# A change to a kernel

A Trainium2 kernel in raw Bass. Each change is traced through the code before it is run; then its result is given, and at the end why.

## The inputs

The reference program's inputs, by name, type and shape:

~~~text
r_dense_features: float32 [512, 128]
ids: int32 [512, 26]
tbl_0: float32 [1250, 128]
tbl_1: float32 [1000, 128]
tbl_2: float32 [1250, 128]
tbl_3: float32 [1250, 128]
tbl_4: float32 [12500, 128]
tbl_5: float32 [1250, 128]
tbl_6: float32 [125000, 128]
tbl_7: float32 [1000, 128]
tbl_8: float32 [12500, 128]
tbl_9: float32 [1250, 128]
tbl_10: float32 [1250, 128]
tbl_11: float32 [1250, 128]
tbl_12: float32 [12500, 128]
tbl_13: float32 [1000, 128]
tbl_14: float32 [12500, 128]
tbl_15: float32 [12500, 128]
tbl_16: float32 [1000, 128]
tbl_17: float32 [12500, 128]
tbl_18: float32 [1250, 128]
tbl_19: float32 [1000, 128]
tbl_20: float32 [1250, 128]
tbl_21: float32 [1000, 128]
tbl_22: float32 [12500, 128]
tbl_23: float32 [1000, 128]
tbl_24: float32 [1250, 128]
tbl_25: float32 [1000, 128]
W_top1: float32 [607, 512]
b_top1: float32 [512]
W_top2: float32 [512, 256]
b_top2: float32 [256]
W_top3: float32 [256, 1]
~~~

## The kernel

This version passes the check below. Parts that the changes do not touch are left out, as marked.

~~~python
from contextlib import ExitStack
import numpy as np
import concourse.bass as bass
from concourse import mybir
F32 = mybir.dt.float32
F32R = mybir.dt.float32r
I32 = mybir.dt.int32
I16 = mybir.dt.int16
ALU = mybir.AluOpType
ACT = mybir.ActivationFunctionType
TABLES = 26
FEATURES = TABLES + 1
SLOTS = 32
COLUMNS = 14
PAIR_PARTS = 4
HOT_GROUPS = ((1,), (2, 3), (7, 13), (16, 19), (21, 23), (25,), (0,))
GROUP_PARTS = (8, 10, 8, 8, 8, 8, 10)
LATE = 256
HOT = tuple(i for group in HOT_GROUPS for i in group)
HOT_PARTS = tuple(parts for group, parts in zip(HOT_GROUPS, GROUP_PARTS) for i in group)
GATHERED = tuple(i for i in range(TABLES) if i not in HOT)
PIECE_PARTS = 4
def group_cuts(g):
    if g == 0:
        return ((0, 2), (2, 4), (6, 2))
    return tuple((c, min(PIECE_PARTS, GROUP_PARTS[g] - c)) for c in range(0, GROUP_PARTS[g], PIECE_PARTS))
PIECES_HOT = [(g, t, c, count) for g in range(len(HOT_GROUPS)) for c, count in group_cuts(g) for t in range(len(HOT_GROUPS[g]))]
PARTS = [(g, c) for g in range(len(HOT_GROUPS)) for c in range(GROUP_PARTS[g])]
UNIT, BLOCK = 32, 64
TOGETHER = 4
UNITS_PER_TILE = 4
GROUPS = 3
SINGLE = len(GATHERED) - GROUPS * TOGETHER
PASSES = 1 + UNITS_PER_TILE
GATHERS = 1 + SINGLE + UNITS_PER_TILE * GROUPS
TURN_BEHIND = {(1, 4): 0, (1, 9): 1, (2, 3): 2, (2, 7): 3, (3, 3): 4, (3, 7): 5, (4, 3): 6, (4, 7): 7, (5, 7): 8}
LOW_BEHIND = ((0, 1), (0, 3), (0, 5), (0, 6), (0, 7), (1, 0), (1, 2), (1, 4), (1, 5), (1, 7), (1, 9), (2, 0), (2, 2), (2, 5), (2, 7), (3, 0), (3, 2), (3, 5), (3, 7), (4, 0), (4, 2), (4, 5), (4, 7), (5, 1), (5, 4), (5, 7))
WARM = (4, 3)
FEATURE_OF = (0, *(1 + i for i in HOT), *(1 + i for i in GATHERED))
def pair_places():
    for k in range(4):
        for g in range(SLOTS):
            for i in range(PAIR_PARTS):
                c = 4 * i + k
                if g >= FEATURES or c >= COLUMNS:
                    yield 32 * k + g, i, None, False
                elif c + 1 <= g <= c + 13:
                    yield 32 * k + g, i, (c, g), False
                elif c + COLUMNS < FEATURES and g != c + COLUMNS:
                    yield 32 * k + g, i, (min(g, c + COLUMNS), max(g, c + COLUMNS)), True
                else:
                    yield 32 * k + g, i, None, False
FREE_ROWS = ((27, 5, 0, 4), (59, 5, 0, 4), (91, 5, 0, 3), (64, 64, 3, 1), (123, 5, 0, 3))
def dense_places():
    return [(p, i) for row, rows, part, parts in FREE_ROWS for i in range(part, part + parts) for p in range(row, row + rows)]
def pieces():
    whole = [(n * BLOCK, BLOCK) for n in range(7)]
    return whole + [(7 * BLOCK, UNIT), (7 * BLOCK + UNIT, UNIT)]
PIECES = pieces()
def sample_order():
    return [first + (2 * h + a) * (size // 4) + q for first, size in PIECES for q in range(size // 4) for a in range(2) for h in range(2)]
def pieces_through(sample):
    return sum(first + count <= sample for first, count in PIECES)
def pass_of(u):
    return PASSES * (u // UNITS_PER_TILE) + 1 + u % UNITS_PER_TILE
def dlrm_program(nc, ids, gathered_tables, hot_ids, hot_tables, dense_t, dense_f, w_pairs, w_dense, w2, columns, last_rows, late_rows, y):
    dim, batch = dense_f.shape
    P = 128
    tiles, units, blocks = batch // P, batch // UNIT, batch // BLOCK
    tile_blocks, quads = P // BLOCK, BLOCK // 4
# ... lines 71 to 73 left out
    piece_ring, ids_ring, rows_ring, hot_ring = 8, 3, 9, 8
# ... lines 75 to 77 left out
    with ExitStack() as ctx:
        def sbuf(name, shape, dt=F32):
            return ctx.enter_context(nc.sbuf_tensor(name, shape, dt))
        def psum(name, shape):
            return ctx.enter_context(nc.psum_tensor(name, shape, F32))
        def sem(name):
            return ctx.enter_context(nc.semaphore(name))
        ids_sb = sbuf("ids_sb", [P, tiles + 1, GATHERS], I32)
        row_at = sbuf("row_at", [P, tiles, GATHERS], I32)
# ... lines 87 to 89 left out
        pairs = sbuf("pairs", [P, 2, 2, PAIR_PARTS, P])
# ... lines 91 to 104 left out
        hot_ids_sb = sbuf("hot_ids_sb", [P, ids_ring, 2, batch], I16)
        table_sb = sbuf("table_sb", [P, piece_ring, PIECE_PARTS * dim])
        table_hi = sbuf("table_hi", [P, piece_ring, PIECE_PARTS * dim], F32R)
        table_lo = sbuf("table_lo", [P, piece_ring, PIECE_PARTS * dim], F32R)
        one_hot = sbuf("one_hot", [P, hot_ring, 2, batch], F32R)
        turn_ps = psum("turn_ps", [P, 2, 512])
        gram_ps = psum("gram_ps", [P, 2, quads, 2 * SLOTS])
        layer1_ps = psum("layer1_ps", [P, 512])
        layer2_ps = psum("layer2_ps", [P, 512])
        first_ids_in, ids_in, dense_in, rows_found = sem("first_ids_in"), sem("ids_in"), sem("dense_in"), sem("rows_found")
        hot_ids_in = [sem(f"hot_ids_in{g}") for g in range(n_groups)]
        piece_in = [sem(f"piece_in{q}") for q in range(n_pieces)]
        weights_in, pair_weights_in, dense_weights_in = sem("weights_in"), sem("pair_weights_in"), sem("dense_weights_in")
        w_summed, w_joined = sem("w_summed"), sem("w_joined")
        slots_zeroed, pairs_zeroed = sem("slots_zeroed"), sem("pairs_zeroed")
        ones_made = sem("ones_made")
        ident_zeroed, ident_made, row_ids_made = sem("ident_zeroed"), sem("ident_made"), sem("row_ids_made")
        hi_made, hi_banked, lo_made, one_hot_made = sem("hi_made"), sem("hi_banked"), sem("lo_made"), sem("one_hot_made")
        part_used, hot_placed = sem("part_used"), sem("hot_placed")
        dense_joined = [sem(f"dense_joined{t}") for t in range(tiles)]
        rows_in = [sem(f"rows_in{p}") for p in range(passes)]
        last_rows_in = sem("last_rows_in")
# ... lines 127 to 135 left out
        def samples_of(p):
            t, h = p // PASSES, p % PASSES - 1
            return (t * P, P) if h < 0 else (t * P + h * UNIT, UNIT)
        def early(p):
            return p // PASSES * P < LATE
        def gathers_of(p):
            return SINGLE + early(p) if p % PASSES == 0 else GROUPS
        def tables_of(p):
            return SINGLE + early(p) if p % PASSES == 0 else GROUPS * TOGETHER
        def pass_columns(p):
            first, size = samples_of(p)
            at = first_gathered - early(p) if size == P else first_gathered + SINGLE
            return features_t[:, first // 2:(first + size) // 2, at:at + tables_of(p), :]
        def turned_pass(p):
            first, size = samples_of(p)
            return turn_ps[:, p % 2, 0:tables_of(p) * size].rearrange("p (s b two) -> p b s two", two=2, b=size // 2)
        last_turned = turn_ps[:, passes % 2, 0:UNIT * TOGETHER]
        def pair_block(n, j, k):
            count = len(range(k, COLUMNS, 4))
            first, size = PIECES[n]
            nq = size // 4
            b = first % P + nq * j
            at = FEATURES * (j % 2)
            src = gram_ps[32 * j:32 * j + FEATURES, (n + 1) % 2, 0:nq, at:at + 2 * COLUMNS].rearrange("p q (h c) -> p h c q", h=2)
            return pairs[32 * k:32 * k + FEATURES, first // P % 2, :, 0:count, b:b + nq], src[:, :, k:k + 4 * (count - 1) + 1:4, :]
        def quadrants_of_act(n):
            return (0,) if n == 7 else (0, 1)
        def hot_bank(g, t):
            return gram_ps[:, g % 2, t * quads // 2:(t + 1) * quads // 2, :].rearrange("p q c -> p (q c)")
        hi_banks = [layer1_ps[:, :], layer2_ps[:, :]]
        def row_id(g, c):
            return row_ids[:, int(GROUP_PARTS[g] == max(GROUP_PARTS)), c:c + 1]
        def first_sample(g):
            return LATE if g == n_groups - 1 else 0
        def tables_through(g):
            return sum(len(group) for group in HOT_GROUPS[:g + 1])
        def hot_table(g, t):
            return tables_through(g) - len(HOT_GROUPS[g]) + t
        def parts_through(g, c):
            return PARTS.index((g, c)) + 1
        def piece_uses(q):
            g, t, first, count = PIECES_HOT[q]
            return parts_through(g, first + count - 1)
        def pieces_of(g):
            return [q for q, piece in enumerate(PIECES_HOT) if piece[0] == g]
        def piece_columns(of, q, c=None):
            g, t, first, count = PIECES_HOT[q]
            span = slice(0, count * dim) if c is None else slice((c - first) * dim, (c - first + 1) * dim)
            return of[:, q % piece_ring, span]
        def piece_with(g, t, c):
            return [q for q, (pg, pt, first, count) in enumerate(PIECES_HOT) if (pg, pt) == (g, t) and first <= c < first + count][0]
        def one_hot_at(g, c):
            return one_hot[:, PARTS.index((g, c)) % hot_ring, :, :]
        layer1_at = [layer1_ps[:, m * P:(m + 1) * P] for m in range(n1)]
        layer2_at = [layer2_ps[:, h * hidden2:(h + 1) * hidden2] for h in range(2)]
        spare = gram_ps[:, 0, quads // 2:quads // 2 + 2, :].rearrange("p q c -> p (q c)")
        last_layer1_at = [layer1_ps[:, 0:P], turn_ps[:, 0, 0:P], turn_ps[:, 1, 0:P], spare]
        y_rows_at = layer1_ps[0:tiles, P:2 * P]
        def piece_in_memory(q):
            g, t, first, count = PIECES_HOT[q]
            at = (sum(HOT_PARTS[:hot_table(g, t)]) + first) * dim
            return hot_tables[:, at:at + count * dim]
        with nc.Block() as block:
            @block.sync
            def _(sp):
                def load_hot_ids(g):
                    first, size = hot_table(g, 0), len(HOT_GROUPS[g])
                    if g >= ids_ring:
                        sp.wait_ge(one_hot_made, parts_through(g - ids_ring, GROUP_PARTS[g - ids_ring] - 1))
                    sp.dma_start(hot_ids_sb[:, g % ids_ring, 0:size, first_sample(g):], hot_ids[:, first:first + size, first_sample(g):]).then_inc(hot_ids_in[g], 16)
                def load_piece(q):
                    if q >= piece_ring:
                        sp.wait_ge(lo_made, q - piece_ring + 1)
                    sp.dma_start(piece_columns(table_sb, q), piece_in_memory(q)).then_inc(piece_in[q], 16)
                sp.dma_start(ids_sb[:, 0:2, :], ids[:, 0:2, :]).then_inc(first_ids_in, 16)
                for q in pieces_of(0):
                    load_piece(q)
                for g in range(1, n_groups):
                    load_hot_ids(g)
                    for q in pieces_of(g):
                        load_piece(q)
                    if g == 1:
                        sp.dma_start(ids_sb[:, 2:, :], ids[:, 2:, :]).then_inc(ids_in, 16)
                    if g == 3:
                        sp.dma_start(w_dense_sb[:, :, :], w_dense).then_inc(dense_weights_in, 16)
                        sp.dma_start(dense_sb[:, :], dense_f).then_inc(dense_in, 16)
                        sp.dma_start(w_pairs_sb[:, :, :], w_pairs).then_inc(pair_weights_in, 16)
                sp.dma_start(w2_sb[:, :, :], w2.rearrange("(c p) n -> p c n", p=P)).then_inc(weights_in, 16)
                sp.dma_start(last_rows_sb[:, :, :], last_rows.broadcast_to([P, 2, hidden2])).then_inc(weights_in, 16)
                sp.dma_start(b1_sb[:, :], columns).then_inc(weights_in, 16)
                sp.dma_start(late_sb[:, :], late_rows).then_inc(weights_in, 16)
                def join_dense(t):
                    at = 0
                    for row, rows_, part, parts in FREE_ROWS:
                        sp.dma_start(pairs[row:row + rows_, t % 2, 0, part:part + parts, :],
                                     dense_t[at:at + rows_ * parts, t * P:(t + 1) * P].rearrange("(i r) b -> r i b", i=parts)
                                     ).then_inc(dense_joined[t], 16)
                        at += rows_ * parts
                sp.wait_ge(w_summed, 1)
                sp.wait_ge(pair_weights_in, 16)
                for d, (p, i) in enumerate(dense_places()[:dim]):
                    if d == 0 or dense_places()[d - 1] != (p - 1, i):
                        run = 1
                        while d + run < dim and dense_places()[d + run] == (p + run, i):
                            run += 1
                        sp.dma_start(w_pairs_sb[p:p + run, i, :], w_dense_sb[d:d + run, 0, :]).then_inc(w_joined, 16)
                sp.wait_ge(pairs_zeroed, 1)
                join_dense(0)
                join_dense(1)
                for t in range(tiles - 2):
                    sp.wait_ge(layer1_done, (t + 1) * n1)
                    join_dense(t + 2)
                sp.wait_ge(y_copied, 1)
                sp.dma_start(y.rearrange("(t p) o -> t (p o)", p=P), y_rows[:, :]).then_inc(y_stored, 16)
                sp.wait_ge(y_stored, 16)
            @block.gpsimd
            def _(pool):
                nc.gpsimd.memset(ident[:, :], 0.0).then_inc(ident_zeroed, 1)
                for kind, parts in enumerate((min(GROUP_PARTS), max(GROUP_PARTS))):
                    nc.gpsimd.iota(row_ids[:, kind, 0:parts], pattern=[[1, parts]], base=0, channel_multiplier=parts,
                                   allow_small_or_imprecise_dtypes=True).then_inc(row_ids_made, 1)
                pool.wait_ge(ident_zeroed, 1)
                nc.gpsimd.affine_select(out=ident[:, :], in_=ident[:, :], compare_op=ALU.not_equal, fill=1.0,
                                        base=0, pattern=[[-1, P]], channel_multiplier=1).then_inc(ident_made, 1)
                nc.gpsimd.memset(features_t[:, batch // 4:, FEATURES:SLOTS, :], 0.0).then_inc(slots_zeroed, 1)
                nc.gpsimd.memset(pairs[:, :, 1, :, :], 0.0).then_inc(pairs_zeroed, 1)
                for t in range(tiles):
                    pool.wait_ge(rows_found, 1 + min(t, 1))
                    for h in range(PASSES):
                        p = PASSES * t + h
                        if p >= rows_ring:
                            pool.wait_ge(turned, p - rows_ring + 1)
                        for m in range(gathers_of(p)):
                            at = m + (not early(p)) if h == 0 else 1 + SINGLE + (h - 1) * GROUPS + m
                            pool.indirect_dma_start(rows[:, p % rows_ring, m, :], None, gathered_tables,
                                                    bass.IndirectOffsetOnAxis(ap=row_at[:, t, at:at + 1], axis=0)
                                                    ).then_inc(last_rows_in if t == tiles - 1 and at == GATHERS - 1
                                                               else rows_in[p], 16)
            @block.scalar
            def _(act):
                act.dma_start(hot_ids_sb[:, 0, 0:1, :], hot_ids[:, 0:1, :]).then_inc(hot_ids_in[0], 16)
                def place_pass(p):
                    act.wait_ge(turned, p + 1)
                    act.copy(pass_columns(p), turned_pass(p)).then_inc(placed, 1)
                def place_last_pass():
                    p, most = passes - 1, TOGETHER * (GROUPS - 1)
                    act.wait_ge(turned, p + 1)
                    act.copy(pass_columns(p)[:, :, 0:most, :], turned_pass(p)[:, :, 0:most, :]).then_inc(placed, 1)
                    act.wait_ge(turned, p + 2)
                    act.copy(pass_columns(p)[:, :, most:, :], last_turned.rearrange("p (s b two) -> p b s two", two=2, s=TOGETHER)).then_inc(placed, 1)
                def split(these):
                    for q in these:
                        act.wait_ge(piece_in[q], 16)
                        if q >= piece_ring:
                            act.wait_ge(part_used, piece_uses(q - piece_ring))
                        nc.scalar.activation(piece_columns(table_hi, q), piece_columns(table_sb, q), ACT.Copy).then_inc(hi_made, 1)
                    for q in these:
                        if q >= 2:
                            act.wait_ge(lo_made, q - 1)
                        act.wait_ge(hi_made, q + 1)
                        nc.scalar.activation(hi_banks[q % 2][:, 0:PIECES_HOT[q][3] * dim], piece_columns(table_hi, q).bitcast(F32),
                                             ACT.Copy).then_inc(hi_banked, 1)
                def place_hot(g):
                    act.wait_ge(part_used, parts_through(g, GROUP_PARTS[g] - 1))
                    first = first_sample(g)
                    for t in range(len(HOT_GROUPS[g])):
                        act.copy(features_t[:, first // 2:batch // 2, 1 + hot_table(g, t), :],
                                 hot_bank(g, t)[:, first:batch].rearrange("p (b two) -> p b two", two=2)).then_inc(hot_placed, 1)
                turn_in = {place: p for place, p in TURN_BEHIND.items()}
                for q in pieces_of(0):
                    split([q])
                split(pieces_of(1)[0:2])
                split(pieces_of(1)[2:4])
                place_hot(0)
                split(pieces_of(1)[4:])
                split(pieces_of(2)[:2])
                place_pass(turn_in[1, 4])
                split(pieces_of(2)[2:])
                place_pass(turn_in[1, 9])
                split(pieces_of(3)[:2])
# ... lines 316 to 320 left out
                place_hot(2)
                split(pieces_of(4)[2:])
                place_pass(turn_in[3, 3])
                split(pieces_of(5))
                place_pass(turn_in[3, 7])
                place_hot(3)
                split(pieces_of(6)[:1])
                place_pass(turn_in[4, 3])
                split(pieces_of(6)[1:])
                place_pass(turn_in[4, 7])
                place_hot(4)
                place_hot(5)
                place_pass(turn_in[5, 7])
                place_hot(6)
                def pairs_of_act(n, quadrants=(0, 1)):
                    act.wait_ge(gram_done, n + 1)
                    for j in quadrants:
                        for k in range(4):
                            last = act.copy(*pair_block(n, j, k))
                    if j == quadrants_of_act(n)[-1]:
                        last.then_inc(pairs_act, 1)
                def layer1_relu(t, at):
                    if t >= 1:
                        act.wait_ge(layer2_done, t)
                    for m in range(n1):
                        if t < tiles - 1:
                            act.wait_ge(layer1_done, (t + 1) * n1)
                        else:
                            act.wait_ge(layer1_done, t * n1 + m + 1)
                        nc.scalar.activation(hidden1_t[:, m, :], at[m], ACT.Relu, bias=b1_sb[:, m:m + 1]).then_inc(layer1_out, 1)
                act.wait_ge(weights_in, 16 * n_other_loads)
                act.wait_ge(pairs_zeroed, 1)
                pairs_of_act(0)
                place_pass(pass_of(7))
                pairs_of_act(1)
                place_pass(PASSES * 2)
                pairs_of_act(2)
# ... lines 358 to 362 left out
                place_pass(pass_of(10))
                place_pass(pass_of(11))
                layer1_relu(1, layer1_at)
                pairs_of_act(5)
                place_pass(PASSES * 3)
                place_pass(pass_of(12))
                place_pass(pass_of(13))
                pairs_of_act(6, (0,))
                place_pass(pass_of(14))
                pairs_of_act(6, (1,))
                layer1_relu(2, layer1_at)
                pairs_of_act(7, (0,))
                place_last_pass()
                pairs_of_act(8)
                layer1_relu(tiles - 1, last_layer1_at)
                act.wait_ge(y_turned, 1)
                act.copy(y_rows[:, :], y_rows_at).then_inc(y_copied, 1)
            @block.vector
            def _(dve):
                nc.vector.memset(features_t[:, 0:batch // 4, FEATURES:SLOTS, :], 0.0).then_inc(slots_zeroed, 1)
                nc.vector.memset(ones[:, :], 1.0).then_inc(ones_made, 1)
                dve.wait_ge(first_ids_in, 16)
                nc.vector.tensor_tensor(row_at[:, 0, :], ids_sb[:, 1, :], ids_sb[:, 0, :], ALU.add).then_inc(rows_found, 1)
                dve.wait_ge(row_ids_made, 2)
                def find_other_rows():
                    dve.wait_ge(ids_in, 16)
                    starts = ids_sb[:, 0:1, :].broadcast_to([P, tiles - 1, GATHERS])
                    nc.vector.tensor_tensor(row_at[:, 1:, :], ids_sb[:, 2:, :], starts, ALU.add).then_inc(rows_found, 1)
                def low_part(q):
                    dve.wait_ge(hi_banked, q + 1)
                    if q >= piece_ring:
                        dve.wait_ge(part_used, piece_uses(q - piece_ring))
                    nc.vector.tensor_tensor(piece_columns(table_lo, q), piece_columns(table_sb, q),
                                            hi_banks[q % 2][:, 0:PIECES_HOT[q][3] * dim], ALU.subtract).then_inc(lo_made, 1)
                def one_hot_part(g, c):
                    size = len(HOT_GROUPS[g])
                    if c == 0:
                        dve.wait_ge(hot_ids_in[g], 16)
                    if parts_through(g, c) > hot_ring:
                        dve.wait_ge(part_used, parts_through(g, c) - hot_ring)
                    nc.vector.tensor_scalar(one_hot_at(g, c)[:, 0:size, first_sample(g):], hot_ids_sb[:, g % ids_ring, 0:size, first_sample(g):], row_id(g, c),
                                            None, ALU.is_equal).then_inc(one_hot_made, 1)
                def sum_dense_weights():
                    dve.wait_ge(dense_weights_in, 16)
                    nc.vector.tensor_tensor(w_dense_sb[:, 0, :], w_dense_sb[:, 0, :], w_dense_sb[:, 1, :], ALU.add).then_inc(w_summed, 1)
                for g in range(n_groups):
                    for c in range(GROUP_PARTS[g]):
                        one_hot_part(g, c)
                        if (g, c) in LOW_BEHIND:
                            low_part(LOW_BEHIND.index((g, c)))
                        if (g, c) == (1, 8):
                            find_other_rows()
                        if (g, c) == (4, 1):
                            sum_dense_weights()
                dve.wait_ge(dense_in, 16)
                nc.vector.tensor_copy(features_t[:, :, 0, :], dense_sb[:, :].rearrange("p (b two) -> p b two", two=2)).then_inc(dense_placed, 1)
                def pairs_of_dve(n):
                    dve.wait_ge(gram_done, n + 1)
                    for j in [j for j in range(4) if j not in quadrants_of_act(n)]:
                        for k in range(4):
                            last = nc.vector.tensor_copy(*pair_block(n, j, k))
                    last.then_inc(pairs_dve, 1)
                def fold(n):
                    dve.wait_ge(pairs_act, n + 1)
                    dve.wait_ge(pairs_dve, n + 1)
                    first, size = PIECES[n]
                    dve.wait_ge(dense_joined[first // P], 16 * len(FREE_ROWS))
                    b = first % P
                    both = pairs[:, first // P % 2, :, :, b:b + size]
                    late = late_sb[:, :].rearrange("p (i o) -> p i o", o=1).broadcast_to([P, PAIR_PARTS, size])
                    nc.vector.copy_predicated(both[:, 0], late, both[:, 1]).then_inc(folded, 1)
                def score(t):
                    dve.wait_ge(layer2_done, t + 1)
                    biased = layer2_at[t % 2]
                    if t < tiles - 1:
                        nc.vector.tensor_tensor(biased2[:, :], layer2_at[t % 2], last_rows_sb[:, 0, :], ALU.add).then_inc(layer2_biased, 1)
                        dve.wait_ge(layer2_biased, t + 1)
                        biased = biased2[:, :]
                    nc.vector.scalar_tensor_tensor(weighed2[:, t % 2, :], biased, 0.0, last_rows_sb[:, 1, :], ALU.max, ALU.mult,
                                                   accum_out=y_columns[:, t:t + 1]).then_inc(y_out, 1)
                dve.wait_ge(weights_in, 16 * n_other_loads)
                dve.wait_ge(pairs_zeroed, 1)
                pairs_of_dve(0)
                pairs_of_dve(1)
                fold(0)
# ... lines 448 to 456 left out
                fold(5)
                score(1)
                pairs_of_dve(6)
                pairs_of_dve(7)
                fold(6)
                fold(7)
                pairs_of_dve(8)
                fold(8)
# ... lines 465 to 467 left out
            def _(pe):
                def turn_pass(p):
                    if p >= 2:
                        pe.wait_ge(placed, p - 1)
                    pe.wait_ge(rows_in[p], 16 * gathers_of(p))
                    for m in range(gathers_of(p)):
                        last = nc.tensor.transpose(turn_ps[:, p % 2, m * P:(m + 1) * P], rows[:, p % rows_ring, m, :], ident[:, :])
                    last.then_inc(turned, 1)
                def turn_last_pass():
                    p = passes - 1
                    pe.wait_ge(placed, p - 1)
                    pe.wait_ge(rows_in[p], 16 * (GROUPS - 1))
                    for m in range(GROUPS - 1):
                        last = nc.tensor.transpose(turn_ps[:, p % 2, m * P:(m + 1) * P], rows[:, p % rows_ring, m, :], ident[:, :])
                    last.then_inc(turned, 1)
                    pe.wait_ge(placed, p)
                    pe.wait_ge(last_rows_in, 16)
                    nc.tensor.transpose(last_turned, rows[:, p % rows_ring, GROUPS - 1, :], ident[:, :]).then_inc(turned, 1)
                def products(n):
                    first, size = PIECES[n]
                    if n < 2:
                        pe.wait_ge(slots_zeroed, 2)
                        pe.wait_ge(dense_placed, 1)
                        pe.wait_ge(hot_placed, n_hot - 1 + n)
                    pe.wait_ge(placed, pass_of((first + size) // UNIT - 1) + 1 + (first + size == batch))
                    if n >= 2:
                        pe.wait_ge(pairs_act, n - 1)
                        pe.wait_ge(pairs_dve, n - 1)
                    for q in range(size // 4):
                        for h in range(2):
                            two = first // 2 + 2 * q
                            last = nc.tensor.matmul(gram_ps[64 * h:64 * h + SLOTS + FEATURES, (n + 1) % 2, q, 0:2 * FEATURES],
                                                    features_t[:, two:two + 2, :, h].rearrange("p a s -> p (a s)")[:, 0:SLOTS + FEATURES],
                                                    features_t[:, two:two + 2, 0:FEATURES, h], start=True, stop=True)
                    last.then_inc(gram_done, 1)
                def layer1_pairs(t, m, at):
                    pe.wait_ge(folded, pieces_through((t + 1) * P))
                    for i in range(PAIR_PARTS):
                        last = nc.tensor.matmul(at[m], w_pairs_sb[:, i, m * P:(m + 1) * P], pairs[:, t % 2, 0, i, :],
                                                start=(i == 0), stop=(i == PAIR_PARTS - 1))
                    last.then_inc(layer1_done, 1)
                def layer1(t, parts):
                    if t >= 1:
                        pe.wait_ge(layer1_out, t * n1)
                    for m in parts:
                        layer1_pairs(t, m, layer1_at)
                def layer2(t):
                    if t >= 1:
                        pe.wait_ge(layer2_biased, t)
                    for i in range(n1):
                        if t == tiles - 1:
                            pe.wait_ge(layer1_out, t * n1 + i + 1)
                        elif i == 0:
                            pe.wait_ge(layer1_out, (t + 1) * n1)
                        last = nc.tensor.matmul(layer2_at[t % 2], hidden1_t[:, i, :], w2_sb[:, i, :],
                                                start=(i == 0 and t < tiles - 1), stop=(i == n1 - 1))
                    last.then_inc(layer2_done, 1)
                def last_bias():
                    pe.wait_ge(layer2_biased, tiles - 1)
                    pe.wait_ge(weights_in, 16 * n_other_loads)
                    pe.wait_ge(ones_made, 1)
                    nc.tensor.matmul(layer2_at[(tiles - 1) % 2], ones[:, :], last_rows_sb[0:1, 0, :], start=True, stop=False)
                pe.wait_ge(ident_made, 1)
                for copies in WARM:
                    idents = ident[:, :].rearrange("p (o c) -> p o c", o=1).broadcast_to([P, copies, P])
                    nc.tensor.matmul(turn_ps[:, 1, 0:copies * P], ident[:, :], idents, start=True, stop=True)
                for g, c in PARTS:
                    if c == 0 and g >= 2:
                        pe.wait_ge(hot_placed, tables_through(g - 2))
                    pe.wait_ge(one_hot_made, parts_through(g, c))
                    for t in range(len(HOT_GROUPS[g])):
                        q = piece_with(g, t, c)
                        if c == PIECES_HOT[q][2]:
                            pe.wait_ge(hi_made, q + 1)
                            pe.wait_ge(lo_made, q + 1)
                        nc.tensor.matmul(hot_bank(g, t)[:, first_sample(g):], piece_columns(table_hi, q, c), one_hot_at(g, c)[:, t, first_sample(g):],
                                         start=(c == 0), stop=False)
                        last = nc.tensor.matmul(hot_bank(g, t)[:, first_sample(g):], piece_columns(table_lo, q, c), one_hot_at(g, c)[:, t, first_sample(g):],
                                                start=False, stop=(c == GROUP_PARTS[g] - 1))
                    last.then_inc(part_used, 1)
                    if (g, c) in TURN_BEHIND:
                        turn_pass(TURN_BEHIND[g, c])
                products(0)
                products(1)
                turn_pass(pass_of(7))
                products(2)
                turn_pass(PASSES * 2)
                products(3)
                turn_pass(pass_of(8))
                turn_pass(pass_of(9))
                pe.wait_ge(w_joined, 16 * n_w_runs)
                layer1(0, (0, 1, 2, 3))
                products(4)
                layer2(0)
                turn_pass(pass_of(10))
                turn_pass(pass_of(11))
                layer1(1, (0, 1, 2, 3))
                products(5)
                layer2(1)
                turn_pass(PASSES * 3)
                turn_pass(pass_of(12))
                layer1(2, (0, 1))
                turn_pass(pass_of(13))
                layer1(2, (2,))
                products(6)
                turn_pass(pass_of(14))
                layer1(2, (3,))
                products(7)
                turn_last_pass()
                products(8)
# ... lines 578 to 581 left out
                layer2(tiles - 1)
                pe.wait_ge(y_out, tiles)
                nc.tensor.transpose(y_rows_at, y_columns[:, :], ident[:, :]).then_inc(y_turned, 1)
def kernel(**inputs):
    import numpy as _np
# ... lines 587 to 591 left out
    def give(name, a):
        a = _np.ascontiguousarray(a)
        arrays[f"in_{name}"] = a
        return nc.dram_tensor(f"in_{name}", a.shape, _mybir.dt.from_np(a.dtype), kind="ExternalInput").ap()
    w1 = _np.asarray(inputs["W_top1"])
    dim = inputs["r_dense_features"].shape[1]
# ... lines 598 to 623 left out
    single_starts = _np.tile(starts[None, :1 + SINGLE], (128, 1))
    unit_starts = _np.tile(_np.repeat(starts[1 + SINGLE:].reshape(GROUPS, TOGETHER).T, UNIT, axis=0), UNITS_PER_TILE)
# ... lines 626 to 646 left out
    y = nc.dram_tensor("y", (inputs["ids"].shape[0], 1), _mybir.dt.float32, kind="ExternalOutput").ap()
# ... lines 648 to 651 left out
~~~

## The check

Each version is built for the chip and then run in the instruction-level simulator with its race detector on. The run must end, and the outputs must be finite and agree with the reference within bounds. A version can fail by a data race, a semaphore race, a deadlock, NaN or inf, wrong values, a read of memory that it has not written, or a refusal by the build. The simulator fills memory that was never written with NaN and refuses most reads of bytes that still belong to an earlier tile.

## Change 1, to the kernel above

~~~diff
--- before.py
+++ after.py
@@ -13,8 +13,8 @@
 SLOTS = 32
 COLUMNS = 14
 PAIR_PARTS = 4
-HOT_GROUPS = ((1,), (2, 3), (7, 13), (16, 19), (21, 23), (25,), (0,))
-GROUP_PARTS = (8, 10, 8, 8, 8, 8, 10)
+HOT_GROUPS = ((1, 7), (2, 3), (13, 16), (19, 21), (23, 25), (0,))
+GROUP_PARTS = (8, 10, 8, 8, 8, 10)
 LATE = 256
 HOT = tuple(i for group in HOT_GROUPS for i in group)
 HOT_PARTS = tuple(parts for group, parts in zip(HOT_GROUPS, GROUP_PARTS) for i in group)
@@ -22,7 +22,7 @@
 PIECE_PARTS = 4
 def group_cuts(g):
     if g == 0:
-        return ((0, 2), (2, 4), (6, 2))
+        return ((0, 2), (2, 2), (4, 4))
     return tuple((c, min(PIECE_PARTS, GROUP_PARTS[g] - c)) for c in range(0, GROUP_PARTS[g], PIECE_PARTS))
 PIECES_HOT = [(g, t, c, count) for g in range(len(HOT_GROUPS)) for c, count in group_cuts(g) for t in range(len(HOT_GROUPS[g]))]
 PARTS = [(g, c) for g in range(len(HOT_GROUPS)) for c in range(GROUP_PARTS[g])]
@@ -33,8 +33,9 @@
 SINGLE = len(GATHERED) - GROUPS * TOGETHER
 PASSES = 1 + UNITS_PER_TILE
 GATHERS = 1 + SINGLE + UNITS_PER_TILE * GROUPS
-TURN_BEHIND = {(1, 4): 0, (1, 9): 1, (2, 3): 2, (2, 7): 3, (3, 3): 4, (3, 7): 5, (4, 3): 6, (4, 7): 7, (5, 7): 8}
-LOW_BEHIND = ((0, 1), (0, 3), (0, 5), (0, 6), (0, 7), (1, 0), (1, 2), (1, 4), (1, 5), (1, 7), (1, 9), (2, 0), (2, 2), (2, 5), (2, 7), (3, 0), (3, 2), (3, 5), (3, 7), (4, 0), (4, 2), (4, 5), (4, 7), (5, 1), (5, 4), (5, 7))
+TURN_BEHIND = {(1, 1): 0, (1, 5): 1, (1, 9): 2, (2, 3): 3, (2, 7): 4, (3, 3): 5, (3, 7): 6, (4, 3): 7, (4, 7): 8, (5, 9): 9}
+LOW_BEHIND = ((0, 1), (0, 1), (0, 2), (0, 2), (0, 4), (0, 4), (0, 7), (1, 0), (1, 2), (1, 3), (1, 4), (1, 6), (1, 7), (1, 8), (2, 0), (2, 2), (2, 5), (2, 7), (3, 0), (3, 2), (3, 5), (3, 7), (4, 0), (4, 2), (4, 5), (4, 7), (5, 3))
+DIRECT = 4
 WARM = (4, 3)
 FEATURE_OF = (0, *(1 + i for i in HOT), *(1 + i for i in GATHERED))
 def pair_places():
@@ -112,6 +113,7 @@
         layer1_ps = psum("layer1_ps", [P, 512])
         layer2_ps = psum("layer2_ps", [P, 512])
         first_ids_in, ids_in, dense_in, rows_found = sem("first_ids_in"), sem("ids_in"), sem("dense_in"), sem("rows_found")
+        second_hot_ids_in = sem("second_hot_ids_in")
         hot_ids_in = [sem(f"hot_ids_in{g}") for g in range(n_groups)]
         piece_in = [sem(f"piece_in{q}") for q in range(n_pieces)]
         weights_in, pair_weights_in, dense_weights_in = sem("weights_in"), sem("pair_weights_in"), sem("dense_weights_in")
@@ -120,6 +122,7 @@
         ones_made = sem("ones_made")
         ident_zeroed, ident_made, row_ids_made = sem("ident_zeroed"), sem("ident_made"), sem("row_ids_made")
         hi_made, hi_banked, lo_made, one_hot_made = sem("hi_made"), sem("hi_banked"), sem("lo_made"), sem("one_hot_made")
+        first_one_hot_made = sem("first_one_hot_made")
         part_used, hot_placed = sem("part_used"), sem("hot_placed")
         dense_joined = [sem(f"dense_joined{t}") for t in range(tiles)]
         rows_in = [sem(f"rows_in{p}") for p in range(passes)]
@@ -156,7 +159,7 @@
             nq = size // 4
             b = first % P + nq * j
             at = FEATURES * (j % 2)
-            src = gram_ps[32 * j:32 * j + FEATURES, (n + 1) % 2, 0:nq, at:at + 2 * COLUMNS].rearrange("p q (h c) -> p h c q", h=2)
+            src = gram_ps[32 * j:32 * j + FEATURES, n % 2, 0:nq, at:at + 2 * COLUMNS].rearrange("p q (h c) -> p h c q", h=2)
             return pairs[32 * k:32 * k + FEATURES, first // P % 2, :, 0:count, b:b + nq], src[:, :, k:k + 4 * (count - 1) + 1:4, :]
         def quadrants_of_act(n):
             return (0,) if n == 7 else (0, 1)
@@ -188,7 +191,7 @@
             return one_hot[:, PARTS.index((g, c)) % hot_ring, :, :]
         layer1_at = [layer1_ps[:, m * P:(m + 1) * P] for m in range(n1)]
         layer2_at = [layer2_ps[:, h * hidden2:(h + 1) * hidden2] for h in range(2)]
-        spare = gram_ps[:, 0, quads // 2:quads // 2 + 2, :].rearrange("p q c -> p (q c)")
+        spare = gram_ps[:, 1, quads // 2:quads // 2 + 2, :].rearrange("p q c -> p (q c)")
         last_layer1_at = [layer1_ps[:, 0:P], turn_ps[:, 0, 0:P], turn_ps[:, 1, 0:P], spare]
         y_rows_at = layer1_ps[0:tiles, P:2 * P]
         def piece_in_memory(q):
@@ -239,7 +242,7 @@
                         while d + run < dim and dense_places()[d + run] == (p + run, i):
                             run += 1
                         sp.dma_start(w_pairs_sb[p:p + run, i, :], w_dense_sb[d:d + run, 0, :]).then_inc(w_joined, 16)
-                sp.wait_ge(pairs_zeroed, 1)
+                sp.wait_ge(pairs_zeroed, 2)
                 join_dense(0)
                 join_dense(1)
                 for t in range(tiles - 2):
@@ -258,22 +261,31 @@
                 nc.gpsimd.affine_select(out=ident[:, :], in_=ident[:, :], compare_op=ALU.not_equal, fill=1.0,
                                         base=0, pattern=[[-1, P]], channel_multiplier=1).then_inc(ident_made, 1)
                 nc.gpsimd.memset(features_t[:, batch // 4:, FEATURES:SLOTS, :], 0.0).then_inc(slots_zeroed, 1)
-                nc.gpsimd.memset(pairs[:, :, 1, :, :], 0.0).then_inc(pairs_zeroed, 1)
+                nc.gpsimd.memset(pairs[:, 1, 1, :, :], 0.0).then_inc(pairs_zeroed, 1)
                 for t in range(tiles):
-                    pool.wait_ge(rows_found, 1 + min(t, 1))
+                    if t > 0:
+                        pool.wait_ge(rows_found, 2)
                     for h in range(PASSES):
                         p = PASSES * t + h
                         if p >= rows_ring:
                             pool.wait_ge(turned, p - rows_ring + 1)
                         for m in range(gathers_of(p)):
                             at = m + (not early(p)) if h == 0 else 1 + SINGLE + (h - 1) * GROUPS + m
+                            if (p, m) == (0, 0):
+                                pool.wait_ge(first_ids_in, 16)
+                                found = ids_sb[:, 1, 0:1]
+                            else:
+                                if (p, m) == (0, 1):
+                                    pool.wait_ge(rows_found, 1)
+                                found = row_at[:, t, at:at + 1]
                             pool.indirect_dma_start(rows[:, p % rows_ring, m, :], None, gathered_tables,
-                                                    bass.IndirectOffsetOnAxis(ap=row_at[:, t, at:at + 1], axis=0)
+                                                    bass.IndirectOffsetOnAxis(ap=found, axis=0)
                                                     ).then_inc(last_rows_in if t == tiles - 1 and at == GATHERS - 1
                                                                else rows_in[p], 16)
             @block.scalar
             def _(act):
                 act.dma_start(hot_ids_sb[:, 0, 0:1, :], hot_ids[:, 0:1, :]).then_inc(hot_ids_in[0], 16)
+                act.dma_start(hot_ids_sb[:, 0, 1:2, :], hot_ids[:, 1:2, :]).then_inc(second_hot_ids_in, 16)
                 def place_pass(p):
                     act.wait_ge(turned, p + 1)
                     act.copy(pass_columns(p), turned_pass(p)).then_inc(placed, 1)
@@ -290,7 +302,9 @@
                             act.wait_ge(part_used, piece_uses(q - piece_ring))
                         nc.scalar.activation(piece_columns(table_hi, q), piece_columns(table_sb, q), ACT.Copy).then_inc(hi_made, 1)
                     for q in these:
-                        if q >= 2:
+                        if q < DIRECT:
+                            continue
+                        if q >= DIRECT + 2:
                             act.wait_ge(lo_made, q - 1)
                         act.wait_ge(hi_made, q + 1)
                         nc.scalar.activation(hi_banks[q % 2][:, 0:PIECES_HOT[q][3] * dim], piece_columns(table_hi, q).bitcast(F32),
@@ -304,12 +318,14 @@
                 turn_in = {place: p for place, p in TURN_BEHIND.items()}
                 for q in pieces_of(0):
                     split([q])
-                split(pieces_of(1)[0:2])
+                split(pieces_of(1)[0:1])
+                split(pieces_of(1)[1:2])
                 split(pieces_of(1)[2:4])
                 place_hot(0)
+                place_pass(turn_in[1, 1])
                 split(pieces_of(1)[4:])
                 split(pieces_of(2)[:2])
-                place_pass(turn_in[1, 4])
+                place_pass(turn_in[1, 5])
                 split(pieces_of(2)[2:])
                 place_pass(turn_in[1, 9])
                 split(pieces_of(3)[:2])
@@ -321,17 +337,15 @@
                 place_hot(2)
                 split(pieces_of(4)[2:])
                 place_pass(turn_in[3, 3])
-                split(pieces_of(5))
+                split(pieces_of(5)[:2])
                 place_pass(turn_in[3, 7])
                 place_hot(3)
-                split(pieces_of(6)[:1])
+                split(pieces_of(5)[2:])
                 place_pass(turn_in[4, 3])
-                split(pieces_of(6)[1:])
                 place_pass(turn_in[4, 7])
                 place_hot(4)
                 place_hot(5)
-                place_pass(turn_in[5, 7])
-                place_hot(6)
+                place_pass(turn_in[5, 9])
                 def pairs_of_act(n, quadrants=(0, 1)):
                     act.wait_ge(gram_done, n + 1)
                     for j in quadrants:
@@ -349,9 +363,8 @@
                             act.wait_ge(layer1_done, t * n1 + m + 1)
                         nc.scalar.activation(hidden1_t[:, m, :], at[m], ACT.Relu, bias=b1_sb[:, m:m + 1]).then_inc(layer1_out, 1)
                 act.wait_ge(weights_in, 16 * n_other_loads)
-                act.wait_ge(pairs_zeroed, 1)
+                act.wait_ge(pairs_zeroed, 2)
                 pairs_of_act(0)
-                place_pass(pass_of(7))
                 pairs_of_act(1)
                 place_pass(PASSES * 2)
                 pairs_of_act(2)
@@ -363,16 +376,16 @@
                 place_pass(pass_of(10))
                 place_pass(pass_of(11))
                 layer1_relu(1, layer1_at)
+                place_pass(PASSES * 3)
                 pairs_of_act(5)
-                place_pass(PASSES * 3)
                 place_pass(pass_of(12))
                 place_pass(pass_of(13))
                 pairs_of_act(6, (0,))
                 place_pass(pass_of(14))
                 pairs_of_act(6, (1,))
+                place_last_pass()
                 layer1_relu(2, layer1_at)
                 pairs_of_act(7, (0,))
-                place_last_pass()
                 pairs_of_act(8)
                 layer1_relu(tiles - 1, last_layer1_at)
                 act.wait_ge(y_turned, 1)
@@ -381,6 +394,7 @@
             def _(dve):
                 nc.vector.memset(features_t[:, 0:batch // 4, FEATURES:SLOTS, :], 0.0).then_inc(slots_zeroed, 1)
                 nc.vector.memset(ones[:, :], 1.0).then_inc(ones_made, 1)
+                nc.vector.memset(pairs[:, 0, 1, :, :], 0.0).then_inc(pairs_zeroed, 1)
                 dve.wait_ge(first_ids_in, 16)
                 nc.vector.tensor_tensor(row_at[:, 0, :], ids_sb[:, 1, :], ids_sb[:, 0, :], ALU.add).then_inc(rows_found, 1)
                 dve.wait_ge(row_ids_made, 2)
@@ -389,27 +403,38 @@
                     starts = ids_sb[:, 0:1, :].broadcast_to([P, tiles - 1, GATHERS])
                     nc.vector.tensor_tensor(row_at[:, 1:, :], ids_sb[:, 2:, :], starts, ALU.add).then_inc(rows_found, 1)
                 def low_part(q):
-                    dve.wait_ge(hi_banked, q + 1)
+                    if q < DIRECT:
+                        dve.wait_ge(hi_made, q + 1)
+                        high = piece_columns(table_hi, q).bitcast(F32)
+                    else:
+                        dve.wait_ge(hi_banked, q + 1 - DIRECT)
+                        high = hi_banks[q % 2][:, 0:PIECES_HOT[q][3] * dim]
                     if q >= piece_ring:
                         dve.wait_ge(part_used, piece_uses(q - piece_ring))
-                    nc.vector.tensor_tensor(piece_columns(table_lo, q), piece_columns(table_sb, q),
-                                            hi_banks[q % 2][:, 0:PIECES_HOT[q][3] * dim], ALU.subtract).then_inc(lo_made, 1)
+                    nc.vector.tensor_tensor(piece_columns(table_lo, q), piece_columns(table_sb, q), high, ALU.subtract).then_inc(lo_made, 1)
                 def one_hot_part(g, c):
                     size = len(HOT_GROUPS[g])
                     if c == 0:
                         dve.wait_ge(hot_ids_in[g], 16)
                     if parts_through(g, c) > hot_ring:
                         dve.wait_ge(part_used, parts_through(g, c) - hot_ring)
-                    nc.vector.tensor_scalar(one_hot_at(g, c)[:, 0:size, first_sample(g):], hot_ids_sb[:, g % ids_ring, 0:size, first_sample(g):], row_id(g, c),
-                                            None, ALU.is_equal).then_inc(one_hot_made, 1)
+                    some = slice(first_sample(g), batch)
+                    if (g, c) == (0, 0):
+                        nc.vector.tensor_scalar(one_hot_at(g, c)[:, 0, :], hot_ids_sb[:, 0, 0, :], row_id(g, c), None, ALU.is_equal).then_inc(first_one_hot_made, 1)
+                        dve.wait_ge(second_hot_ids_in, 16)
+                        nc.vector.tensor_scalar(one_hot_at(g, c)[:, 1, :], hot_ids_sb[:, 0, 1, :], row_id(g, c), None, ALU.is_equal).then_inc(one_hot_made, 1)
+                    else:
+                        nc.vector.tensor_scalar(one_hot_at(g, c)[:, 0:size, some], hot_ids_sb[:, g % ids_ring, 0:size, some], row_id(g, c),
+                                                None, ALU.is_equal).then_inc(one_hot_made, 1)
                 def sum_dense_weights():
                     dve.wait_ge(dense_weights_in, 16)
                     nc.vector.tensor_tensor(w_dense_sb[:, 0, :], w_dense_sb[:, 0, :], w_dense_sb[:, 1, :], ALU.add).then_inc(w_summed, 1)
                 for g in range(n_groups):
                     for c in range(GROUP_PARTS[g]):
                         one_hot_part(g, c)
-                        if (g, c) in LOW_BEHIND:
-                            low_part(LOW_BEHIND.index((g, c)))
+                        for q, place in enumerate(LOW_BEHIND):
+                            if place == (g, c):
+                                low_part(q)
                         if (g, c) == (1, 8):
                             find_other_rows()
                         if (g, c) == (4, 1):
@@ -441,7 +466,7 @@
                     nc.vector.scalar_tensor_tensor(weighed2[:, t % 2, :], biased, 0.0, last_rows_sb[:, 1, :], ALU.max, ALU.mult,
                                                    accum_out=y_columns[:, t:t + 1]).then_inc(y_out, 1)
                 dve.wait_ge(weights_in, 16 * n_other_loads)
-                dve.wait_ge(pairs_zeroed, 1)
+                dve.wait_ge(pairs_zeroed, 2)
                 pairs_of_dve(0)
                 pairs_of_dve(1)
                 fold(0)
@@ -457,8 +482,8 @@
                 fold(5)
                 score(1)
                 pairs_of_dve(6)
+                fold(6)
                 pairs_of_dve(7)
-                fold(6)
                 fold(7)
                 pairs_of_dve(8)
                 fold(8)
@@ -496,7 +521,7 @@
                     for q in range(size // 4):
                         for h in range(2):
                             two = first // 2 + 2 * q
-                            last = nc.tensor.matmul(gram_ps[64 * h:64 * h + SLOTS + FEATURES, (n + 1) % 2, q, 0:2 * FEATURES],
+                            last = nc.tensor.matmul(gram_ps[64 * h:64 * h + SLOTS + FEATURES, n % 2, q, 0:2 * FEATURES],
                                                     features_t[:, two:two + 2, :, h].rearrange("p a s -> p (a s)")[:, 0:SLOTS + FEATURES],
                                                     features_t[:, two:two + 2, 0:FEATURES, h], start=True, stop=True)
                     last.then_inc(gram_done, 1)
@@ -534,8 +559,11 @@
                 for g, c in PARTS:
                     if c == 0 and g >= 2:
                         pe.wait_ge(hot_placed, tables_through(g - 2))
-                    pe.wait_ge(one_hot_made, parts_through(g, c))
                     for t in range(len(HOT_GROUPS[g])):
+                        if (g, c, t) == (0, 0, 0):
+                            pe.wait_ge(first_one_hot_made, 1)
+                        elif t == 0 or (g, c) == (0, 0):
+                            pe.wait_ge(one_hot_made, parts_through(g, c))
                         q = piece_with(g, t, c)
                         if c == PIECES_HOT[q][2]:
                             pe.wait_ge(hi_made, q + 1)
@@ -549,29 +577,28 @@
                         turn_pass(TURN_BEHIND[g, c])
                 products(0)
                 products(1)
-                turn_pass(pass_of(7))
+                turn_pass(PASSES * 2)
                 products(2)
-                turn_pass(PASSES * 2)
+                turn_pass(pass_of(8))
                 products(3)
-                turn_pass(pass_of(8))
                 turn_pass(pass_of(9))
                 pe.wait_ge(w_joined, 16 * n_w_runs)
                 layer1(0, (0, 1, 2, 3))
                 products(4)
+                turn_pass(pass_of(10))
                 layer2(0)
-                turn_pass(pass_of(10))
                 turn_pass(pass_of(11))
                 layer1(1, (0, 1, 2, 3))
+                turn_pass(PASSES * 3)
                 products(5)
                 layer2(1)
-                turn_pass(PASSES * 3)
                 turn_pass(pass_of(12))
                 layer1(2, (0, 1))
                 turn_pass(pass_of(13))
                 layer1(2, (2,))
                 products(6)
+                layer1(2, (3,))
                 turn_pass(pass_of(14))
-                layer1(2, (3,))
                 products(7)
                 turn_last_pass()
                 products(8)
~~~

### Trace

1. The diff in order:
- Regroups the hot tables: six groups, 2+2+2+2+2+1 = 11 tables; `group_cuts(0)` becomes (0,2),(2,2),(4,4).
- `TURN_BEHIND` now holds passes 0..9; `LOW_BEHIND` has new entries; `DIRECT = 4`.
- New semaphores `second_hot_ids_in` and `first_one_hot_made`.
- Gram half becomes `n % 2` in `products` and `pair_block`; `spare` moves to half 1.
- The `pairs` zeroing is split over Pool and DVE, with waits at 2.
- Pool's first gather takes offsets from `ids_sb[:, 1, 0:1]`.
- ACT: second hot-id load, splits without banking for q < 4, places reordered, pass 9 earlier, `place_last_pass` before relu 2.
- DVE: direct low parts, first one-hot in two instructions, several lows per place, `fold(6)` before `pairs_of_dve(7)`.
- PE: finer one-hot wait; turns and layers reordered.

2. Counts. Pieces: group 0 gives q0..q5, group 1 q6..q11, groups 2, 3 and 4 q12..q23, group 5 q24..q26, so 27. `LOW_BEHIND` has 7+7+4+4+4+1 = 27 entries. Gathered tables stay 26-11 = 15 and SINGLE = 3, so an early single pass fills 4*128 = 512 columns, one bank. The hot set is unchanged and every table keeps its part count.

3. Are the direct lows ordered? q0: ACT writes `table_hi` and increments `hi_made`; DVE waits `hi_made >= q + 1` and reads it as F32 from SBUF. This is a new DVE read of `table_hi`. ACT rewrites slot 0 at q8 behind `part_used >= 2`; PE reached that after `pe.wait_ge(lo_made, q + 1)` for q0 and q1, so the read is over. SP reloads `table_sb` slot 0 behind `lo_made >= 1`, and that low itself followed the hi copy. Closed. Both inputs are in SBUF from partition 0, so they share a quadrant.

4. Bank counts. The first banked piece is q4; DVE waits `hi_banked >= q + 1 - DIRECT` = 1. q5 waits 2. q6 reuses the bank of q4 and ACT waits `lo_made >= 5`, meaning q4's low is done. q26 waits lo 25 on ACT and DVE waits bank count 23. All consistent, and pieces 4 and 5 need no earlier wait since nothing used those banks.

5. Can the low and one-hot rings deadlock? Part 9 (1,0) waits `part_used` 1, needing q0 and q1, issued behind (0,1). Part 11 needs 3, with q2 and q3 behind (0,2). Part 13 needs 5, with q4 and q5 behind (0,4). q12 behind (1,7) needs 8; q14 behind (2,0) needs 12; q16 behind (2,5), part 24, needs 16; q18 at part 27 needs 18; q20 at 32 needs 22; q22 at 35 needs 26; q24 at 40 needs 30; q26 at 46 needs 34. Each needed part has its one-hot and lows issued earlier. Part 51 needs 43, with q24 already issued. No cycle.

6. ACT against PE in the hot phase. Place 0 needs the turn at (1,1), part 10, which needs q6 and q7, both split before it. Place 1 needs (1,5), with q8 and q9 split before. Turn 2 at (1,9) needs placed 1 and q10, q11. ACT's banked q13 waits lo 12 (q11 behind (1,6)), fine. Turn 7 at (4,3) needs placed 6: place 5 follows split q22, q23, whose last bank waits lo 22 (q21 behind (3,7)), and one-hot 34 needs part 26. Split q24, q25 waits lo 24 (q23 behind (4,2)), one-hot 37 needing part 29. `place_hot(3)` precedes q26, so (5,0) gets hot_placed 8. Turn 9 at (5,9) waits placed 8 and ACT place 7 depends only on (4,3) and q26, whose bank needs lo 25 at (4,5). Lines 316 to 320 are left out; the surviving keys (2,3) and (2,7) now name passes 3 and 4, which fit between place 2 and place 5.

7. SP: hot ids for g = 3, 4, 5 wait `one_hot_made` 8, 18, 26. Each lies before the pieces it precedes are needed. `ids_in` follows q11, which waits lo 4, before DVE blocks at (1,8).

8. The split first one-hot. Does PE read table 1's half early? For (0,0,0) it waits `first_one_hot_made`; at t = 1 it waits `one_hot_made` 1. DVE waits `second_hot_ids_in` before the second half, which also covers later parts of group 0. `one_hot_made` still rises once per part. Slot reuse needs part 1 used. Closed.

9. The first gather skips adding the start. Its bytes come with `first_ids_in`, and Pool waits 16. The value is right if column 0's start is zero. That column is table 0, since `at = m + (not early)` gives 0; the lines that form `starts` are left out. The later gathers wait `rows_found` 1, tiles after the first wait 2.

10. Gram halves. Group 4 used half 0, and `products(0)` writes half 0 after hot_placed 10 = tables through group 4. `products(1)` writes half 1 after 11. Later n waits for pairs n-2 on both engines, the same half. `spare` is half 1, quads 8 and 9; `products(7)` used half 1 quads 0..7, `products(8)` half 0. The last layer waits all nine folds, so no reader remains.

11. Zeroing: Pool covers buffer 1, DVE buffer 0; SP, ACT and DVE wait 2, the sum of all increments. Closed.

12. Tail. Needs for `products` 0..8: placed 3, 5, 8, 10, 13, 15, 18, 19, 21. PE turns 10, 11, 12 before products 4, then 13, 14, 15 before products 5; ACT places 13 and 14, runs relu 1 (layer2(0) and layer1(1) precede), place 15, pairs 5. Turn 15 needs placed 14, met before relu 1. Turn 16, 17, products 6, layer1(2,3), turn 18, products 7 (placed 19, pairs 6), last turn: ACT's place 18 and last place match. Relu 2 waits layer1_done 12, already issued. Fold 6 needs pairs_act 7 and the tile 3 join, released by layer1_done 8. No cycle in the printed order; lines 358 to 362 and 448 to 456 are left out.

13. Moving `place_last_pass` ahead of relu 2 removes an implied order: placed 21 used to mean relu 2 had read `layer1_ps`. Does the last layer1 overwrite it? It waits for all folds, fold 8 waits pairs_act 9, and ACT issues `pairs_of_act(8)` after relu 2; the Trainium skill's PSUM page describes ScalarE's queue as strict FIFO. `hidden1_t` is protected by `layer2_done` 3. `turn_ps` is free since products 8 waits placed 21. Closed.

14. Weighing: no printed line opens a fault. The riskiest new access is DVE's read of `table_hi`, closed by the `hi_made` wait and by `lo_made` ahead of `part_used`. What remains is the unseen zero start of table 0, where an error would give wrong values. The forecast is a pass.

Verdict before the run: it passes the check (chance of passing: 87 in 100).

### Result

The version passed the check. It also gave the right result on a Trainium2 chip.

## Why change 1 passed

A near version failed with a data race:

~~~text
PsumBankConflict: PSUM bank conflict (core 0): Activation READ(gram_ps) and the earlier PE WRITE(gram_ps) both use PSUM bank 4, partitions 0-31, and nothing orders them: the earlier instruction is PE instruction #231 and engine Activation is only synchronized with PE instructions through #219.
Prior Instruction I-1384 :  PE Matmult out=[dt.float32@gram_ps_set+1280:[[2048, 59], [1, 54]]] in=[dt.float32@features_t_set+512:[[16384, 128], [64, 2], [2, 27]], dt.float32@features_t_set+512:[[16384, 128], [2, 59]]] start_tensor_calc=True stop_tensor_calc=True tile_size=(128, 64) tile_position=(0, 0) 
[cut]
~~~

From that version to this one:

~~~diff
--- before.py
+++ after.py
@@ -160,5 +160,5 @@
             b = first % P + nq * j
             at = FEATURES * (j % 2)
-            src = gram_ps[32 * j:32 * j + FEATURES, (n + 1) % 2, 0:nq, at:at + 2 * COLUMNS].rearrange("p q (h c) -> p h c q", h=2)
+            src = gram_ps[32 * j:32 * j + FEATURES, n % 2, 0:nq, at:at + 2 * COLUMNS].rearrange("p q (h c) -> p h c q", h=2)
             return pairs[32 * k:32 * k + FEATURES, first // P % 2, :, 0:count, b:b + nq], src[:, :, k:k + 4 * (count - 1) + 1:4, :]
         def quadrants_of_act(n):
@@ -192,5 +192,5 @@
         layer1_at = [layer1_ps[:, m * P:(m + 1) * P] for m in range(n1)]
         layer2_at = [layer2_ps[:, h * hidden2:(h + 1) * hidden2] for h in range(2)]
-        spare = gram_ps[:, 0, quads // 2:quads // 2 + 2, :].rearrange("p q c -> p (q c)")
+        spare = gram_ps[:, 1, quads // 2:quads // 2 + 2, :].rearrange("p q c -> p (q c)")
         last_layer1_at = [layer1_ps[:, 0:P], turn_ps[:, 0, 0:P], turn_ps[:, 1, 0:P], spare]
         y_rows_at = layer1_ps[0:tiles, P:2 * P]
@@ -522,5 +522,5 @@
                         for h in range(2):
                             two = first // 2 + 2 * q
-                            last = nc.tensor.matmul(gram_ps[64 * h:64 * h + SLOTS + FEATURES, (n + 1) % 2, q, 0:2 * FEATURES],
+                            last = nc.tensor.matmul(gram_ps[64 * h:64 * h + SLOTS + FEATURES, n % 2, q, 0:2 * FEATURES],
                                                     features_t[:, two:two + 2, :, h].rearrange("p a s -> p (a s)")[:, 0:SLOTS + FEATURES],
                                                     features_t[:, two:two + 2, 0:FEATURES, h], start=True, stop=True)
~~~

`products(0)` waits only for `hot_placed` at `n_hot - 1 + n`, which is 10. With six groups those ten tables are groups 0 to 4. Table eleven, group 5, may still be unread in `gram_ps` half 5 % 2 = 1. The index `n % 2` sends `products(0)` to half 0, last used by group 4. `products(1)` takes half 1 after `hot_placed` 11.

The near version wrote `(n + 1) % 2`, so `products(0)` went to half 1. Its message fits. Offset 1280 is 1024 + 4 * 64, which is half 1, q = 4. `features_t_set+512` is `two` = 8, so n = 0. The reader is likely the copy in `place_hot(5)`: group 5's only table lies in the first bank of half 1, and ACT was synchronized with PE only through #219, before #231. Its read begins at column 256, where q = 4 writes, so unread sums could be overwritten too (not run on a chip).

The kernel before the change used `(n + 1) % 2` safely. Its seven groups ended in half 0, and `hot_placed` 10 covered group 5 in half 1. The rule comes from the message and the Trainium skill's PSUM page: two engines' accesses to one bank and quadrant must be ordered. The wait and index come from the code.

The trace in hindsight. The forecast was right. Step 10 decided it: "Group 4 used half 0, and `products(0)` writes half 0 after hot_placed 10". Recounted, tables 1 to 10 are groups 0 to 4, and table 11 sits in half 1. Step 14 ranked the `table_hi` read as riskiest, while the near run shows the gram half was a tight place.

Step 9 left the start of table 0 open; the correct result, on the chip too, indicates that the omitted addition does no harm. Steps 6 and 12 rested partly on left-out lines, as they said. Steps 10 and 13 take the last layer's fold wait from `layer1_pairs`, though the lines that issue that layer are left out.

To carry over. When the number of groups that alternate between two PSUM halves changes parity, recompute which half the last group occupies, and check that the next phase's first write goes to the half its wait count has already released.
